# A change to a kernel

A Trainium2 kernel in raw Bass. Each change is traced through the code before it is run; then its result is given, and at the end why.

## The inputs

From the reference program:

~~~python
kernel_name = 'mk_sandwich_d1_jaxref_r4_b998a3'
~~~

The reference program's inputs, by name, type and shape:

~~~text
L0_attn_x: float32 [2, 2048, 256]
L0_attn_in_proj_W: float32 [2048, 256]
L0_attn_in_proj_b: float32 [2048]
L0_attn_conv_w: float32 [512, 4]
L0_attn_conv_b: float32 [512]
L0_attn_dyn_W: float32 [96, 512]
L0_attn_dyn_b: float32 [96]
L0_attn_dt_c: float32 [32]
L0_attn_selB_W: float32 [64, 512]
L0_attn_selC_W: float32 [64, 512]
L0_attn_seldt_W: float32 [32, 512]
L0_attn_beta_W: float32 [32, 512]
L0_attn_beta_b: float32 [32]
L0_attn_rg_W: float32 [32, 512]
L0_attn_rg_b: float32 [32]
L0_attn_ug_W: float32 [32, 512]
L0_attn_ug_b: float32 [32]
L0_attn_Q_W: float32 [1024, 512]
L0_attn_out_W: float32 [256, 512]
L0_attn_D: float32 [512]
L0_attn_rms_w: float32 [256]
L0_attn_gn_w: float32 [512]
L0_attn_gn_b: float32 [512]
L0_ffn_Wr: float32 [256, 8]
L0_ffn_W1: float32 [8, 256, 1024]
L0_ffn_b1: float32 [8, 1024]
L0_ffn_W2: float32 [8, 1024, 256]
L0_ffn_b2: float32 [8, 256]
~~~

## The kernel

This version passes the check below. Parts that the changes do not touch are left out, as marked.

~~~python
from contextlib import ExitStack
import concourse.bass as bass
from concourse import mybir
F32 = mybir.dt.float32
U32 = mybir.dt.uint32
ALU = mybir.AluOpType
ACT = mybir.ActivationFunctionType
AX = mybir.AxisListType
P = 128
B, S, DM, DI, H, HD = 2, 2048, 256, 512, 32, 16
L = S // P
KM, KI = DM // P, DI // P
NCH = S // 512
NSM = 11
E, FF = 8, 1024
FT = FF // P
# ... lines 17 to 22 stand in the diff
def build(nc, x, wv, wz, wk, wq, wsm, wo, cols, bk_row, bsm_row, dtc_row, rope, ident_d, group_d,
          wr, w1, b1, w2, b2, out):
    with ExitStack() as ctx:
        def sb(name, shape, dt=F32):
            return ctx.enter_context(nc.sbuf_tensor(name, shape, dt))
        def sem(name):
            return ctx.enter_context(nc.semaphore(name))
        kz = sb("kz", [P, 17408])
        uT = sb("uT", [P, KI * S])
        xnT = sb("xnT", [P, KM, S])
# ... lines 33 to 35 left out
        coef = sb("coef", [P, 11 * 512])
        work = sb("work", [P, 7680])
        col = sb("col", [P, NCOL])
        bk_s = sb("bk_s", [1, 2 * DI])
        bsm_s = sb("bsm_s", [P, NSM * H])
        dtc_s = sb("dtc_s", [P, H])
        ident = sb("ident", [P, P])
# ... lines 43 to 51 left out
        ps = ctx.enter_context(nc.psum_tensor("ps", [P, 8, 512], F32))
# ... lines 53 to 60 left out
        y_tok = kz[:, 5120:13312].rearrange("p (j n) -> p j n", j=L)
        hid = kz[:, 3072:5120]
        x2T = kz[:, 5120:9216].rearrange("p (k t) -> p k t", k=KM)
        x1_back = kz[:, 5120:9216].rearrange("p (j d) -> p j d", j=L)
        w1_r = [kz[:, 9216 + 1024 * r:9728 + 1024 * r].rearrange("p (k n) -> p k n", k=KM) for r in range(WR)]
# ... lines 66 to 72 stand in the diff
        x_in = uT[:, 0:L * DM].rearrange("p (j d) -> p j d", j=L)
        x_c = uT[:, L * DM:2 * L * DM].rearrange("p (j d) -> p j d", j=L)
        x_re = coef[:, 0:L * DM].rearrange("p (j d) -> p j d", j=L)
        x1_tok = x_re
        wv_s = wshare[:, 0:KM * DI].rearrange("p (k n) -> p k n", k=KM)
        wsm_s = wshare[:, KM * DI:KM * DI + KI * NSM * H].rearrange("p (k n) -> p k n", k=KI)
        wk_s = wshare[:, 2560:4608].rearrange("p (k i n) -> p k i n", k=KM, i=2)
        wq_s = wshare[:, 0:4096].rearrange("p (k i n) -> p k i n", k=KI, i=2)
        cf = coef[:].rearrange("p (q j h) -> p q j h", q=11, j=L)
        G_, H_, RHO, CV, CVS = 0, 4, 8, 9, 10
# ... lines 83 to 86 left out
        mv = small[:, 96:128].rearrange("p (j s) -> p j s", s=2)
        mean1, rs1 = small[:, 128:144], small[:, 144:160]
        t0, t1, t2 = small[:, 160:176], small[:, 176:192], small[:, 192:208]
# ... lines 90 to 98 left out
        b1_s = small[:, 400:416].rearrange("p (e f) -> p e f", e=2)
        spc = small[:, 416:448]
        sp_t = small[:, 448:480]
        rs2, m2 = small[:, 480:496], small[:, 496:512]
# ... lines 103 to 109 stand in the diff
        wk_loaded = sem("wk_loaded")
        eb_loaded = sem("eb_loaded")
        w_loaded = [sem(f"w_loaded{r}") for r in range(WR)]
        k_stored = [sem(f"k_stored{r}") for r in range(KR1)]
# ... lines 114 to 122 left out
        x1_stored = sem("x1_stored")
        x1_loaded = sem("x1_loaded")
        k_ready = sem("k_ready")
        out_stored = sem("out_stored")
# ... lines 127 to 132 stand in the diff
        u_ready = sem("u_ready")
        sm_ready = sem("sm_ready")
# ... lines 135 to 140 stand in the diff
        kq_ready = sem("kq_ready")
        kq_used = sem("kq_used")
        ut_ready = sem("ut_ready")
# ... lines 144 to 176 left out
        consts_loaded = sem("consts_loaded")
# ... lines 178 to 191 left out
        def HS(n):
            return work[:, n * 512:(n + 1) * 512].rearrange("p (j h) -> p j h", j=L)
        block = ctx.enter_context(nc.Block())
        @block.sync
        def _(sp):
            def load(dst, src):
                sp.dma_start(dst, src).then_inc(consts_loaded, 16)
# ... lines 199 to 205 stand in the diff
                sp.dma_start(wv_s, wv.rearrange("(k p) n -> p k n", p=P)).then_inc(wa_loaded, 16)
# ... lines 207 to 214 stand in the diff
                chosen = []
                for e in range(2):
                    ex = sp.value_load(idx[0:1, e:e + 1], min_val=0, max_val=E - 1)
                    chosen.append(ex)
                    sp.dma_start(b1_s[:, e], b1[bass.ds(ex, 1)].rearrange("e p f -> p (e f)")
                                 ).then_inc(eb_loaded, 16)
                    sp.dma_start(b2_s[:, e], b2[bass.ds(ex, 1)].to_broadcast([P, DM])).then_inc(eb_loaded, 16)
                return chosen
            def load_pairs(b, chosen, first, last):
                for p in range(first, last):
                    if p >= WR:
                        sp.wait_ge(d_done, b * NF + 2 * (p - WR) + 2)
                    f = 2 * (p % FT)
                    ex, f = chosen[f // FT], f % FT
                    sp.dma_start(w1_r[p % WR], w1[bass.ds(ex, 1)].rearrange("e (k p) n -> p (e k) n", p=P)
                                 [:, :, f * P:(f + 2) * P]).then_inc(w_loaded[p % WR], 16)
                    sp.dma_start(w2_r[p % WR], w2[bass.ds(ex, 1)].rearrange("e (f p) n -> p (e f) n", p=P)
                                 [:, f:f + 2, :]).then_inc(w_loaded[p % WR], 16)
            def pairs_for(units):
                return min(max((units - 1) // 2 + WR, WR), NF // 2)
            load_x(0)
            load(ident[:], ident_d[:])
            load(col[:], cols[:])
            load_wa(0)
            load(bk_s[:], bk_row[:])
            load(bsm_s[:], bsm_row.to_broadcast([P, NSM * H]))
            load(dtc_s[:], dtc_row.to_broadcast([P, H]))
            load(wz_s[:], wz.rearrange("(k p) n -> p k n", p=P))
# ... lines 243 to 258 stand in the diff
                        sp.dma_start(kap_d[L - 1 - i], kz[:, (i % KR1) * 1024:(i % KR1 + 1) * 1024]
                                     ).then_inc(k_stored[i % KR1], 16)
                    if b > 0:
                        load_pairs(b - 1, chosen, pairs_for(UNITS[i]), pairs_for(UNITS[i + 1]))
                sp.wait_ge(end_ready, b * 2 + 1)
                sp.dma_start(wq_s, wq.rearrange("(k p) i n -> p k i n", p=P)).then_inc(wq_loaded, 16)
                if b > 0:
                    load_pairs(b - 1, chosen, pairs_for(UNITS[L]), NF // 2)
                    sp.wait_ge(h_ready, b * NF)
                    sp.wait_ge(x1_stored, 16 * b)
                    sp.dma_start(x1_back, x1_d[:]).then_inc(x1_loaded, 16)
                    sp.wait_ge(d_done, b * NF)
                for j in range(3, L):
                    if b > 0 and j == 5:
                        sp.wait_ge(out_ready, b)
                        sp.dma_start(out[b - 1].rearrange("(c j) d -> c j d", j=L), x1_back).then_inc(out_stored, 16)
                    i = L - 1 - j
                    sp.wait_ge(k_stored[i % KR1], k_stored_count(b, i))
                    if j >= 5:
                        sp.wait_ge(yt_ready, b * L + j - 4)
                    slot = k2_slot(j)
                    sp.dma_start(kz[:, slot * 1024:(slot + 1) * 1024], kap_d[j]).then_inc(k_loaded[j % KR2], 16)
                sp.wait_ge(kq_used, 2 * L * b + 2 * L)
                sp.dma_start(x_re, x[b].rearrange("(c j) d -> c j d", j=L)).then_inc(xr_loaded, 16)
            chosen = choose_experts(B - 1)
            load_pairs(B - 1, chosen, 0, NF // 2)
            sp.wait_ge(out_ready, B)
            sp.dma_start(out[B - 1].rearrange("(c j) d -> c j d", j=L), x1_tok).then_inc(out_stored, 16)
            sp.wait_ge(out_stored, 16 * B)
        @block.tensor
        def _(pe):
            mm, tr = nc.tensor.matmul, nc.tensor.transpose
            def normed_x(b):
                for j in range(L):
# ... lines 293 to 306 stand in the diff
                        t = mm(ps[:, i % 4, :], wv_s[:, k, g * P:(g + 1) * P], xnT[:, k, n * 512:(n + 1) * 512],
# ... lines 308 to 319 stand in the diff
                if i >= 2:
                    pe.wait_ge(ut_used, 2 * L * b + i - 1)
                if i == L:
                    pe.wait_ge(mt_ready, b * 2 + 2)
                for g in range(KI):
                    t = tr(ps[:, (2 if i < L else 4) + i % 2, g * P:(g + 1) * P], uT3[:, g, j * P:(j + 1) * P], ident[:])
                t.then_inc(ut_ready, 1)
            def keys(b):
                pe.wait_ge(v_done, b * NV + KI * NCH)
                pe.wait_ge(wk_loaded, b * 16 + 16)
                for i in range(L):
                    j = L - 1 - i
                    token_u(b, i, j)
                    if i >= 1:
                        pe.wait_ge(kq_used, 2 * L * b + i)
# ... lines 335 to 342 left out
            def turn_ends(b):
                pe.wait_ge(kq_used, 2 * L * b + L)
# ... lines 345 to 361 left out
            def turn_y(b, j):
                pe.wait_ge(kq_used, 2 * L * b + L + j + 1)
# ... lines 364 to 372 left out
            def queries(b):
# ... lines 374 to 376 left out
                for j in range(L):
                    if j + 1 < L:
                        token_u(b, L + j + 1, j + 1)
                    if j >= 2:
                        pe.wait_ge(kq_used, 2 * L * b + L + j - 1)
# ... lines 382 to 397 left out
            def gates_and_output(b):
                pe.wait_ge(kq_used, 2 * L * b + 2 * L)
                pe.wait_ge(ut_used, 2 * L * b + 2 * L)
                def z(n):
                    for g in range(KI):
                        i = n * KI + g
                        if i >= 4:
                            pe.wait_ge(sz_ready, b * NV + i - 3)
# ... lines 406 to 410 left out
                for n in range(NCH):
                    if n + 1 < NCH:
                        z(n + 1)
                    pe.wait_ge(y2_ready, b * NV + (n + 1) * KI)
# ... lines 415 to 430 left out
            def router(b):
# ... lines 432 to 437 left out
                mm(ps[:, 7, 0:2], onerow[:], wrow[:, 0:2], start=True, stop=True).then_inc(wb_ready, 1)
            def experts(b, first, last):
                def up(i):
                    f = i % (2 * FT)
                    p, r, n = i // 2, i // 2 % WR, i // (2 * FT)
                    if i == 0:
                        pe.wait_ge(eb_loaded, b * 64 + 64)
                    pe.wait_ge(w_loaded[r], 32 * (b * (NF // 2 // WR) + p // WR + 1))
                    if i >= 2:
                        pe.wait_ge(h_done, b * NF + i - 1)
                    for k in range(KM):
                        t = mm(ps[:, 4 + i % 2, :], w1_r[r][:, k, (f % 2) * P:(f % 2 + 1) * P],
                               x2T[:, k, n * 512:(n + 1) * 512], start=(k == 0), stop=(k == KM - 1))
                    t.then_inc(h_ready, 1)
                def down(i):
                    f = i % (2 * FT)
                    p, r, n = i // 2, i // 2 % WR, i // (2 * FT)
                    pe.wait_ge(h_done, b * NF + i + 1)
                    pe.wait_ge(w2s_ready, b * (NF // 2) + p + 1)
                    if f == 0 and n > 0:
                        pe.wait_ge(f_used, b * NCH + n)
                    for q in range(4):
                        t = mm(ps[:, 6 + q // 2, (q % 2) * DM:(q % 2 + 1) * DM], hbuf(i)[:, q * P:(q + 1) * P],
                               w2_r[r][:, f % 2, :], start=(f == 0 and q % 2 == 0), stop=(f == 2 * FT - 1),
                               skip_group_check=True)
                    t.then_inc(d_done, 1)
                for i in range(first, last):
                    up(i)
                    if i >= 1:
                        down(i - 1)
                if last == NF:
                    down(NF - 1)
            pe.wait_ge(consts_loaded, 16 * 9)
            pe.wait_ge(const_ready, 1)
            for b in range(B):
# ... lines 473 to 475 left out
                if b > 0:
                    pe.wait_ge(sm_done, b * L + L)
# ... lines 478 to 480 left out
                if b > 0:
                    experts(b - 1, UNITS[L], NF)
                    pe.wait_ge(f_used, b * NCH)
# ... lines 484 to 490 left out
        def _(act):
            n_chain = [0]
            af = nc.scalar.activation
            def link(ins):
                n_chain[0] += 1
                ins.then_inc(act_chain, 1)
                act.wait_ge(act_chain, n_chain[0])
            def root(b, k, dst, src, eps):
                act.wait_ge(st_vec, b * 5 + k)
                af(dst, src, ACT.Sqrt, bias=eps).then_inc(st_act, 1)
            def normed_x(b):
                root(b, 1, t1, mv[:, :, 1], eps5)
# ... lines 503 to 541 stand in the diff
                    act.wait_ge(end_turned, b * 2 + o + 1)
                    for i in range(3):
                        t = af(mt[:, :, o, :, i].rearrange("p c g -> p g c"),
                               ps[:, (3 * o + i) % 4, :].rearrange("p (g c) -> p g c", g=KI), ACT.Copy)
                    t.then_inc(mt_ready, 1)
                if b > 0:
                    experts(b - 1, UNITS[L], NF)
                    last_root(b - 1)
                    act.wait_ge(out_stored, 16 * b)
                for j in range(L):
                    act.wait_ge(yt_ready, b * L + j + 1)
                    af(y_tok[:, j], ps[:, 6 + j % 2, :], ACT.Copy).then_inc(yt_done, 1)
            def gates_and_norms(b):
                root(b, 3, gt, gt, eps5)
                act.wait_ge(xr_loaded, b * 16 + 16)
                for n in range(NCH):
                    for g in range(KI):
                        i = n * KI + g
                        act.wait_ge(z_ready, b * NV + i + 1)
                        if i >= 2:
                            act.wait_ge(y2_ready, b * NV + i - 1)
# ... lines 563 to 567 left out
                        af(yn, yn, ACT.Identity, scale=gA[:, g:g + 1], bias=gB[:, g:g + 1]).then_inc(yn_ready, 1)
# ... lines 569 to 588 left out
            def router(b):
                act.wait_ge(idx_ready, b + 1)
                af(wrow[:, 2:3], wrow[:, 3:4], ACT.Exp).then_inc(st_act, 1)
            def experts(b, first, last):
                def evict(n):
                    act.wait_ge(d_done, b * NF + (n + 1) * 2 * FT)
                    for q in range(2):
                        t = af(r_tok[:, 4 * n + 2 * q:4 * n + 2 * q + 2, :],
                               ps[:, 6 + q, :].rearrange("p (j d) -> p j d", j=2), ACT.Copy)
                    t.then_inc(f_used, 1)
                for i in range(first, last):
                    f = i % (2 * FT)
                    p, r, n = i // 2, i // 2 % WR, i // (2 * FT)
                    if i == 0:
                        act.wait_ge(eb_loaded, b * 64 + 64)
                        act.wait_ge(wbc_ready, b + 1)
                    if i % 2 == 0:
                        act.wait_ge(w_loaded[r], 32 * (b * (NF // 2 // WR) + p // WR + 1))
                        af(w2_r[r], w2_r[r], ACT.Copy, scale=wbc[:, f // FT:f // FT + 1]).then_inc(w2s_ready, 1)
                    act.wait_ge(h_ready, b * NF + i + 1)
                    if i >= 4:
                        act.wait_ge(d_done, b * NF + i - 3)
                    af(hbuf(i), ps[:, 4 + i % 2, :], ACT.Gelu, bias=b1_s[:, f // FT, f % FT:f % FT + 1]
                       ).then_inc(h_done, 1)
                    if f == 0 and n > 0:
                        evict(n - 1)
                if last == NF:
                    evict(NCH - 1)
            def last_root(b):
                act.wait_ge(fin_vec, b + 1)
                af(t1, mv[:, :, 1], ACT.Sqrt, bias=eps5).then_inc(fin_act, 1)
                act.wait_ge(fin_ln, b + 1)
                for j in range(L):
                    af(r_tok[:, j], r_tok[:, j], ACT.Identity, scale=rs2[:, j:j + 1], bias=nb[:, j:j + 1]
# ... lines 623 to 634 stand in the diff
            experts(B - 1, 0, NF)
            last_root(B - 1)
        @block.vector
        def _(dve):
            n_chain = [0]
            v = nc.vector
            def link(ins):
                n_chain[0] += 1
                ins.then_inc(vec_chain, 1)
                dve.wait_ge(vec_chain, n_chain[0])
            tt, tsc = v.tensor_tensor, v.tensor_scalar
            def stt(o, a, s1, c, op0, op1):
                return v.scalar_tensor_tensor(out=o, in0=a, scalar=s1, in1=c, op0=op0, op1=op1)
            MUL, ADD, SUB, MAX = ALU.mult, ALU.add, ALU.subtract, ALU.max
            def after(n):
                dve.wait_ge(vec_chain, n)
            def mark(ins):
                n_chain[0] += 1
                ins.then_inc(vec_chain, 1)
                return n_chain[0]
            def stats(j, src):
                return mark(v.bn_stats(st6[:, j, :], src))
            def moments(seen):
# ... lines 658 to 665 left out
                mark(tsc(mean, mean, 0.5, None, MUL))
                after(d)
                return stt(var, var, 1.0 / DM, dd, MUL, ADD)
            def inverse_std(b, k, seen):
                moments(seen).then_inc(st_vec, 1)
                dve.wait_ge(st_vec, b * 5 + k)
                dve.wait_ge(st_act, b * 6 + k)
# ... lines 673 to 680 stand in the diff
                dve.wait_ge(st_act, b * 6 + 1)
                link(v.reciprocal(rs1, t1))
                link(tt(t0, rs1, rs1, MUL))
                tt(t0, t0, mv[:, :, 1], MUL).then_inc(st_vec, 1)
                dve.wait_ge(st_vec, b * 5 + 2)
# ... lines 686 to 807 stand in the diff
                return ap.unsqueeze(len(ap.shape)).to_broadcast([*ap.shape, HD])
            def pass_1(b):
                X = tmp[:, 0:2048].rearrange("p (a i n) -> p a i n", a=2, i=2)
# ... lines 811 to 815 left out
                def rotate(i, a):
# ... lines 817 to 822 left out
                    else:
                        tt(by_head(R[:, 1], 1), K, wide(cf[:, G_ + 2:G_ + 4, L - 1 - i]), MUL).then_inc(kq_used, 1)
                def rotated(i):
                    after(at["r0"])
                    dve.wait_ge(kq_used, 2 * L * b + i + 1)
# ... lines 828 to 830 left out
                def value(i):
# ... lines 832 to 834 left out
                    tt(by_head(vs[i % 2], 0), by_head(ps[:, 2 + i % 2, :], 0), wide(cf[:, CVS, L - 1 - i]), MUL).then_inc(ut_used, 1)
# ... lines 836 to 885 left out
            def chunk_scan(b):
                ef = endf[:].rearrange("p (o a c h) -> p o a c h", o=2, a=2, c=3)
# ... lines 888 to 894 left out
                prod = small[:, 520:544].rearrange("p (o g i) -> p o g i", o=2, g=KI)
# ... lines 896 to 903 left out
            def pass_2(b):
# ... lines 905 to 910 left out
                def value(j):
# ... lines 912 to 914 left out
                    tt(by_head(vh, 0), by_head(ps[:, 4 + j % 2, :], 0), wide(cf[:, CV, j]), MUL).then_inc(ut_used, 1)
# ... lines 916 to 921 left out
                def query(j):
                    after(at["o"])
                    dve.wait_ge(kq_ready, 2 * L * b + L + j + 1)
                    tt(k2(j), X[:, :, 0], ps[:, 2 * (j % 2):2 * (j % 2) + 2, :], MUL).then_inc(kq_used, 1)
# ... lines 926 to 964 left out
                dve.wait_ge(kq_used, 2 * L * b + 2 * L)
# ... lines 966 to 970 left out
            def group_norm(b):
# ... lines 972 to 980 left out
                tt(gt, gsb[:, :, 1], gt, SUB).then_inc(st_vec, 1)
# ... lines 982 to 986 left out
                tt(gB, col[:, C_GB:C_GB + KI], gB, SUB).then_inc(gn_ready, 1)
            def residual(b, n):
                for j in range(4 * n, 4 * n + 4):
                    dve.wait_ge(xl_ready, b * L + j + 1)
                    dve.wait_ge(o_ready, b * L + j + 1)
                    tt(r_tok[:, j], r_tok[:, j], ps[:, 4 + j % 2, 0:DM], ADD).then_inc(o_used, 1)
                    if j > 0:
                        dve.wait_ge(o_used, b * L + j)
                        seen = stats(j - 1, r_tok[:, j - 1])
                if n == NCH - 1:
                    dve.wait_ge(o_used, b * L + L)
                    seen = stats(L - 1, r_tok[:, L - 1])
                return seen
            def gates_and_norms(b):
                def gated(i):
                    return work[:, 1024 + (i % 2) * 512:1536 + (i % 2) * 512]
                def gate(i):
                    n, g = i // KI, i % KI
                    dve.wait_ge(yn_ready, b * NV + i + 1)
                    if i >= 2:
                        dve.wait_ge(y2_ready, b * NV + i - 1)
# ... lines 1008 to 1010 left out
                def skip(i):
                    n, g = i // KI, i % KI
                    stt(y2(n)[:, g, :], uT3[:, g, n * 512:(n + 1) * 512], col[:, C_D + g:C_D + g + 1], gated(i), MUL, ADD).then_inc(y2_ready, 1)
# ... lines 1014 to 1034 left out
            def router(b):
                dve.wait_ge(x2t_done, b * L + L)
                link(v.tensor_reduce(pooled, pool_j, AX.X, ADD))
                tsc(pooled, pooled, 1.0 / S, None, MUL).then_inc(pooled_ready, 1)
# ... lines 1039 to 1043 left out
                tt(wrow[:, 3:4], mx8[:, 1:2], mx8[:, 0:1], SUB).then_inc(idx_ready, 1)
# ... lines 1045 to 1051 left out
                v.tensor_copy(wbc, ps[:, 7, 0:2]).then_inc(wbc_ready, 1)
                dve.wait_ge(wbc_ready, b + 1)
            def expert_norm(b):
# ... lines 1055 to 1059 left out
                for j in range(L):
                    dve.wait_ge(f_used, b * NCH + j // 4 + 1)
# ... lines 1062 to 1070 left out
                stt(nb, mv[:, :, 0], -1.0, rs2, MUL, MUL).then_inc(fin_ln, 1)
# ... lines 1072 to 1076 left out
                t.then_inc(out_ready, 1)
                dve.wait_ge(out_ready, b + 1)
            link(v.memset(eps5, 1e-5))
            link(v.memset(eps6, 1e-6))
# ... lines 1081 to 1087 stand in the diff
                heads(b)
                pass_1(b)
                chunk_scan(b)
                if b > 0:
# ... lines 1092 to 1103 left out
def kernel(**inputs):
# ... lines 1105 to 1107 left out
    t = {k.replace("L0_attn_", "a_").replace("L0_ffn_", "f_"): np.asarray(v) for k, v in inputs.items()}
    W, bias = t["a_in_proj_W"], t["a_in_proj_b"]
    def by_component(w):
        return np.moveaxis(w.reshape(-1, 2, w.shape[-1]), 1, 0)
    def tiles(v):
        return v.reshape(-1, P).T
# ... lines 1114 to 1122 stand in the diff
        x=t["a_x"],
        wv=W[3 * DI:].T, wz=W[:DI].T,
        wk=by_component(W[DI:3 * DI]).transpose(2, 0, 1), wq=by_component(t["a_Q_W"]).transpose(2, 0, 1),
        wsm=wsm, wo=t["a_out_W"].T,
        cols=np.concatenate([cw, tiles(t["a_conv_b"]), tiles(bias[3 * DI:]), tiles(bias[:DI]), tiles(t["a_D"]),
# ... lines 1128 to 1138 left out
~~~

## The check

Each version is built for the chip and then run in the instruction-level simulator with its race detector on. The run must end, and the outputs must be finite and agree with the reference within bounds. A version can fail by a data race, a semaphore race, a deadlock, NaN or inf, wrong values, a read of memory that it has not written, or a refusal by the build. The simulator fills memory that was never written with NaN and refuses most reads of bytes that still belong to an earlier tile.

## Change 1, to the kernel above

~~~diff
--- before.py
+++ after.py
@@ -17,6 +17,7 @@
 NV = KI * NCH
 NF = NCH * 2 * FT
 KR1, KR2, WR = 3, 5, 4
+UH = 5
 UNITS = [14 + 9 * i // 4 for i in range(L + 1)]
 C_CW, C_CB, C_BV, C_BZ, C_D, C_GW, C_GB, C_RMS = 0, 16, 20, 24, 28, 32, 36, 40
 NCOL = 42
@@ -66,7 +67,9 @@
         w2_r = [kz[:, 9728 + 1024 * r:10240 + 1024 * r].rearrange("p (f n) -> p f n", f=2) for r in range(WR)]
         r_tok = kz[:, 13312:17408].rearrange("p (j d) -> p j d", j=L)
         VB = 19 * P
-        vbuf = [work[:, i * VB:(i + 1) * VB].rearrange("p (j c) -> p j c", c=P) for i in range(2)]
+        vbuf = [v.rearrange("p (j c) -> p j c", c=P) for v in
+                (work[:, 0:VB], work[:, VB:2 * VB], work[:, 2 * VB:3 * VB], kz[:, 0:VB])]
+        NORD = (3, 0, 1, 2)
         sall = coef[:].rearrange("p (q j h) -> p q j h", q=NSM, j=L)
         sall_j = coef[:].rearrange("p (q j h) -> p j q h", q=NSM, j=L)
         uT3 = uT[:].rearrange("p (g t) -> p g t", g=KI)
@@ -103,7 +106,7 @@
         one_c = small[:, 512:513]
         dd, nb = small[:, 544:560], small[:, 560:576]
         nb1 = mean1
-        x_loaded = sem("x_loaded")
+        x_loaded = [sem(f"x_loaded{q}") for q in range(4)]
         xr_loaded = sem("xr_loaded")
         wa_loaded = sem("wa_loaded")
         wq_loaded = sem("wq_loaded")
@@ -127,6 +130,7 @@
         xc_ready = sem("xc_ready")
         xt_ready = sem("xt_ready")
         xt_done = sem("xt_done")
+        xt_copied = sem("xt_copied")
         v_ready = sem("v_ready")
         v_done = sem("v_done")
         conv_done = sem("conv_done")
@@ -135,6 +139,7 @@
         sm_done = sem("sm_done")
         hd_vec = sem("hd_vec")
         hd_act = sem("hd_act")
+        sp_ready = sem("sp_ready")
         st_vec = sem("st_vec")
         st_act = sem("st_act")
         rope_loaded = sem("rope_loaded")
@@ -199,7 +204,9 @@
             def load_x(b):
                 if b > 0:
                     sp.wait_ge(y2_ready, b * NV)
-                sp.dma_start(x_in, x[b].rearrange("(c j) d -> c j d", j=L)).then_inc(x_loaded, 16)
+                for q in range(4):
+                    sp.dma_start(x_in[:, 4 * q:4 * q + 4], x[b].rearrange("(c j) d -> c j d", j=L)[:, 4 * q:4 * q + 4]
+                                 ).then_inc(x_loaded[q], 16)
             def load_wa(b):
                 if b > 0:
                     sp.wait_ge(kq_ready, b * 2 * L)
@@ -207,8 +214,7 @@
                 sp.dma_start(wsm_s, wsm.rearrange("(k p) n -> p k n", p=P)).then_inc(wa_loaded, 16)
                 sp.dma_start(wk_s, wk.rearrange("(k p) i n -> p k i n", p=P)).then_inc(wk_loaded, 16)
             def load_rope(b):
-                if b > 0:
-                    sp.wait_ge(kq_used, b * 2 * L)
+                sp.wait_ge(conv_done, b * NV + NV)
                 sp.dma_start(HS(14), rope[:]).then_inc(rope_loaded, 16)
             def choose_experts(b):
                 sp.wait_ge(idx_ready, b + 1)
@@ -243,16 +249,17 @@
             load(wo_s[:], wo.rearrange("(k p) n -> p k n", p=P))
             load(wr_s[:], wr.rearrange("(k p) n -> p k n", p=P))
             load(group[:], group_d[:])
-            load_rope(0)
             for b in range(B):
                 if b > 0:
                     load_wa(b)
-                    load_rope(b)
                     load_x(b)
                     sp.wait_ge(x1_ready, b * L)
                     sp.dma_start(x1_d[:], x1_tok).then_inc(x1_stored, 16)
                     chosen = choose_experts(b - 1)
-                    load_pairs(b - 1, chosen, 0, pairs_for(UNITS[0]))
+                    load_pairs(b - 1, chosen, 0, WR)
+                load_rope(b)
+                if b > 0:
+                    load_pairs(b - 1, chosen, WR, pairs_for(UNITS[0]))
                 for i in range(L):
                     if i < L - 3:
                         sp.wait_ge(k_ready, b * L + i + 1)
@@ -293,14 +300,16 @@
                     pe.wait_ge(xc_ready, b * L + j + 1)
                     if j >= 2:
                         pe.wait_ge(xt_done, b * L + j - 1)
+                        pe.wait_ge(xt_copied, b * L + j - 1)
                     for k in range(KM):
                         t = tr(ps[:, 4 + j % 2, k * P:(k + 1) * P], x_c[:, j, k * P:(k + 1) * P], ident[:])
                     t.then_inc(xt_ready, 1)
             def values(b):
                 pe.wait_ge(wa_loaded, b * 32 + 32)
                 pe.wait_ge(xt_done, b * L + L)
+                pe.wait_ge(xt_copied, b * L + L)
                 for i in range(KI * NCH):
-                    g, n = i // NCH, i % NCH
+                    n, g = NORD[i // KI], i % KI
                     if i >= 4:
                         pe.wait_ge(v_done, b * NV + i - 3)
                     for k in range(KM):
@@ -308,12 +317,12 @@
                                start=(k == 0), stop=(k == KM - 1))
                     t.then_inc(v_ready, 1)
             def head_projections(b):
-                pe.wait_ge(u_ready, b * KI + KI)
                 for j in range(L):
-                    if j >= 2:
-                        pe.wait_ge(sm_done, b * L + j - 1)
+                    pe.wait_ge(u_ready, b * NV + KI * (j // 4 + 1))
+                    if j >= 4:
+                        pe.wait_ge(sm_done, b * L + j - 3)
                     for k in range(KI):
-                        t = mm(ps[:, 6 + j % 2, 0:NSM * H], uT3[:, k, j * P:(j + 1) * P], wsm_s[:, k, :],
+                        t = mm(ps[:, 4 + j % 4, 0:NSM * H], uT3[:, k, j * P:(j + 1) * P], wsm_s[:, k, :],
                                start=(k == 0), stop=(k == KI - 1))
                     t.then_inc(sm_ready, 1)
             def token_u(b, i, j):
@@ -503,39 +512,43 @@
                 root(b, 2, t1, t0, eps6)
                 for j in range(L):
                     act.wait_ge(xt_ready, b * L + j + 1)
-                    for k in range(KM):
-                        t = af(xnT[:, k, j * P:(j + 1) * P], ps[:, 4 + j % 2, k * P:(k + 1) * P], ACT.Copy,
-                               scale=col[:, C_RMS + k:C_RMS + k + 1])
-                    t.then_inc(xt_done, 1)
+                    af(xnT[:, 0, j * P:(j + 1) * P], ps[:, 4 + j % 2, 0:P], ACT.Copy,
+                       scale=col[:, C_RMS:C_RMS + 1]).then_inc(xt_done, 1)
             def values_and_u(b):
-                for g in range(KI + 1):
-                    if g < KI:
-                        if g >= 2:
-                            act.wait_ge(conv_done, b * KI + g - 1)
-                        for n in range(NCH):
-                            i = g * NCH + n
-                            act.wait_ge(v_ready, b * NV + i + 1)
-                            af(vbuf[g % 2][:, 3 + 4 * n:7 + 4 * n, :],
-                               ps[:, i % 4, :].rearrange("p (j c) -> p j c", c=P),
-                               ACT.Identity, bias=col[:, C_BV + g:C_BV + g + 1]).then_inc(v_done, 1)
-                    if g >= 1:
-                        act.wait_ge(conv_done, b * KI + g)
-                        af(uT3[:, g - 1, :], uT3[:, g - 1, :], ACT.Silu).then_inc(u_ready, 1)
+                for i in range(NV):
+                    n, g = NORD[i // KI], i % KI
+                    act.wait_ge(v_ready, b * NV + i + 1)
+                    af(vbuf[g][:, 3 + 4 * n:7 + 4 * n, :],
+                       ps[:, i % 4, :].rearrange("p (j c) -> p j c", c=P),
+                       ACT.Identity, bias=col[:, C_BV + g:C_BV + g + 1]).then_inc(v_done, 1)
+                for i in range(NV):
+                    n, g = i // KI, i % KI
+                    act.wait_ge(conv_done, b * NV + i + 1)
+                    ug = uT3[:, g, n * 512:(n + 1) * 512]
+                    af(ug, ug, ACT.Silu).then_inc(u_ready, 1)
+            def fixed_steps():
+                link(af(sp_t, dtc_s[:], ACT.Abs))
+                link(af(sp_t, sp_t, ACT.Exp, scale=-1.0))
+                af(sp_t, sp_t, ACT.Ln, bias=one_c).then_inc(sp_ready, 1)
             def heads(b):
+                both = work[:, 0:1024]
+                act.wait_ge(sm_done, b * L + L)
+                link(af(both, coef[:, 0:1024], ACT.Abs))
+                link(af(both, both, ACT.Exp, scale=-1.0))
+                af(both, both, ACT.Ln, bias=one_c).then_inc(hd_act, 1)
                 act.wait_ge(hd_vec, b * 5 + 1)
-                for t, src in ((HS(0), sall[:, 0]), (HS(1), sall[:, 3]), (sp_t, dtc_s[:])):
-                    link(af(t, src, ACT.Abs))
-                    link(af(t, t, ACT.Exp, scale=-1.0))
-                    af(t, t, ACT.Ln, bias=one_c).then_inc(hd_act, 1)
+                af(HS(4), HS(3), ACT.Abs).then_inc(hd_act, 1)
                 af(sall[:, 8:11], sall[:, 8:11], ACT.Sigmoid).then_inc(hd_act, 1)
                 act.wait_ge(hd_vec, b * 5 + 2)
-                af(HS(4), HS(3), ACT.Abs).then_inc(hd_act, 1)
+                af(HS(9), HS(9), ACT.Ln).then_inc(hd_act, 1)
                 act.wait_ge(hd_vec, b * 5 + 3)
-                af(HS(9), HS(9), ACT.Ln).then_inc(hd_act, 1)
+                af(work[:, 13 * 512:15 * 512], work[:, 10 * 512:12 * 512], ACT.Sqrt).then_inc(hd_act, 1)
                 act.wait_ge(hd_vec, b * 5 + 4)
                 af(HS(9), HS(9), ACT.Tanh, scale=0.5).then_inc(hd_act, 1)
+                if b > 0:
+                    experts(b - 1, 0, UH)
                 act.wait_ge(hd_vec, b * 5 + 5)
-                af(work[:, 12 * 512:15 * 512], work[:, 9 * 512:12 * 512], ACT.Sqrt).then_inc(hd_act, 1)
+                af(HS(12), HS(9), ACT.Sqrt).then_inc(hd_act, 1)
             def passes(b):
                 act.wait_ge(end_ready, b * 2 + 2)
                 for o in range(2):
@@ -623,12 +636,13 @@
                        ).then_inc(fn_ready, 1)
             act.wait_ge(consts_loaded, 16 * 9)
             act.wait_ge(const_ready, 1)
+            fixed_steps()
             for b in range(B):
                 normed_x(b)
                 values_and_u(b)
                 heads(b)
                 if b > 0:
-                    experts(b - 1, 0, UNITS[L])
+                    experts(b - 1, UH, UNITS[L])
                 passes(b)
                 gates_and_norms(b)
                 router(b)
@@ -673,8 +687,8 @@
                 link(v.reciprocal(rs2, t1))
                 stt(nb, mv[:, :, 0], -1.0, rs2, MUL, MUL).then_inc(ln_ready, 1)
             def normed_x(b):
-                dve.wait_ge(x_loaded, b * 16 + 16)
                 for j in range(L):
+                    dve.wait_ge(x_loaded[j // 4], b * 16 + 16)
                     seen = stats(j, x_in[:, j, :])
                 moments(seen).then_inc(st_vec, 1)
                 dve.wait_ge(st_vec, b * 5 + 1)
@@ -686,122 +700,181 @@
                 dve.wait_ge(st_act, b * 6 + 2)
                 link(v.reciprocal(t2, t1))
                 link(tt(t2, t2, rs1, MUL))
-                for j in range(L):
-                    tsc(x_c[:, j, :], x_in[:, j, :], mv[:, j, 0:1], t2[:, j:j + 1], SUB, MUL).then_inc(xc_ready, 1)
+                dve.wait_ge(consts_loaded, 16 * 9)
+                for j in range(L + 2):
+                    if j < L:
+                        tsc(x_c[:, j, :], x_in[:, j, :], mv[:, j, 0:1], t2[:, j:j + 1], SUB, MUL).then_inc(xc_ready, 1)
+                    if j >= 2:
+                        dve.wait_ge(xt_ready, b * L + j - 1)
+                        tsc(xnT[:, 1, (j - 2) * P:(j - 1) * P], ps[:, 4 + j % 2, P:2 * P],
+                            col[:, C_RMS + 1:C_RMS + 2], None, MUL).then_inc(xt_copied, 1)
                 link(stt(nb1, mv[:, :, 0], -1.0, rs1, MUL, MUL))
             def convolution(b):
+                def coeff(g, k):
+                    return col[:, C_CW + 4 * g + k:C_CW + 4 * g + k + 1]
+                def acc(n, g):
+                    return uT3[:, g, n * 512:(n + 1) * 512].rearrange("p (j c) -> p j c", c=P)
                 for g in range(KI):
-                    dve.wait_ge(v_done, b * NV + (g + 1) * NCH)
-                    V, acc = vbuf[g % 2], uT3[:, g, :].rearrange("p (j c) -> p j c", c=P)
-                    link(v.memset(V[:, 0:3, 0:1], 0.0))
-                    link(v.tensor_copy(V[:, 0:3, 1:P], V[:, L:L + 3, 0:P - 1]))
-                    w = lambda k: col[:, C_CW + 4 * g + k:C_CW + 4 * g + k + 1]
-                    link(tsc(acc, V[:, 3:19, :], w(3), col[:, C_CB + g:C_CB + g + 1], MUL, ADD))
-                    for k in (2, 1):
-                        link(stt(acc, V[:, k:k + L, :], w(k), acc, MUL, ADD))
-                    stt(acc, V[:, 0:L, :], w(0), acc, MUL, ADD).then_inc(conv_done, 1)
-                    dve.wait_ge(conv_done, b * KI + g + 1)
+                    mark(v.memset(vbuf[g][:, 0:3, 0:1], 0.0))
+                dve.wait_ge(v_done, b * NV + KI)
+                for g in range(KI):
+                    seen = mark(v.tensor_copy(vbuf[g][:, 0:3, 1:P], vbuf[g][:, L:L + 3, 0:P - 1]))
+                after(seen)
+                for n in range(NCH):
+                    dve.wait_ge(v_done, b * NV + (min(n + 2, NCH)) * KI)
+                    done = [mark(tsc(acc(n, g), vbuf[g][:, 3 + 4 * n:7 + 4 * n, :], coeff(g, 3),
+                                     col[:, C_CB + g:C_CB + g + 1], MUL, ADD)) for g in range(KI)]
+                    if n >= 2:
+                        head_tile(b, 4 * (n - 2))
+                    for k in (2, 1, 0):
+                        for g in range(KI):
+                            after(done[g])
+                            tap = stt(acc(n, g), vbuf[g][:, k + 4 * n:k + 4 * n + 4, :], coeff(g, k), acc(n, g), MUL, ADD)
+                            if k > 0:
+                                done[g] = mark(tap)
+                            else:
+                                tap.then_inc(conv_done, 1)
+                        if n >= 2:
+                            head_tile(b, 4 * (n - 2) + 3 - k)
+                for j in range(8, L):
+                    head_tile(b, j)
+            def head_tile(b, j):
+                if b > 0 and j == 0:
+                    dve.wait_ge(x1_stored, 16 * b)
+                dve.wait_ge(sm_ready, b * L + j + 1)
+                tt(sall_j[:, j], ps[:, 4 + j % 4, 0:NSM * H].rearrange("p (q h) -> p q h", q=NSM),
+                   bsm_s[:].rearrange("p (q h) -> p q h", q=NSM), ADD).then_inc(sm_done, 1)
             def heads(b):
-                if b > 0:
-                    dve.wait_ge(x1_stored, 16 * b)
-                for j in range(L):
-                    dve.wait_ge(sm_ready, b * L + j + 1)
-                    tt(sall_j[:, j], ps[:, 6 + j % 2, 0:NSM * H].rearrange("p (q h) -> p q h", q=NSM),
-                       bsm_s[:].rearrange("p (q h) -> p q h", q=NSM), ADD).then_inc(sm_done, 1)
-                    dve.wait_ge(sm_done, b * L + j + 1)
-                tt(HS(2), sall[:, 1], sall[:, 2], ADD).then_inc(hd_vec, 1)
-                dve.wait_ge(hd_vec, b * 5 + 1)
+                if b == 0:
+                    dve.wait_ge(sp_ready, 1)
+                    link(stt(spc, dtc_s[:], 0.0, sp_t, MAX, ADD))
+                dve.wait_ge(sm_done, b * L + L)
+                link(tt(HS(2), sall[:, 2], sall[:, 3], ADD))
                 dve.wait_ge(rope_loaded, b * 16 + 16)
                 tt(HS(3), HS(2), HS(14), ADD).then_inc(hd_vec, 1)
-                dve.wait_ge(hd_vec, b * 5 + 2)
-                dve.wait_ge(hd_act, b * 8 + 3)
-                link(stt(HS(0), sall[:, 0], 0.0, HS(0), MAX, ADD))
-                link(stt(HS(1), sall[:, 3], 0.0, HS(1), MAX, ADD))
-                link(stt(spc, dtc_s[:], 0.0, sp_t, MAX, ADD))
-                dve.wait_ge(hd_act, b * 8 + 4)
-                dve.wait_ge(hd_act, b * 8 + 5)
+                dve.wait_ge(hd_act, b * 7 + 1)
+                link(stt(work[:, 0:1024], coef[:, 0:1024], 0.0, work[:, 0:1024], MAX, ADD))
+                dve.wait_ge(hd_act, b * 7 + 2)
                 link(stt(HS(5), HS(4), 1e-4, HS(0), ADD, ADD))
                 link(v.reciprocal(HS(5), HS(5)))
                 link(tt(HS(5), HS(5), spc.unsqueeze(1).to_broadcast([P, L, H]), MUL))
                 link(tt(HS(5), HS(5), HS(1), ADD))
-                link(stt(HS(6), HS(5), 0.5, HS(0), MUL, MUL))
-                link(stt(HS(7), HS(5), 0.5, HS(3), MUL, MUL))
-                link(tt(HS(8), HS(6), HS(6), MUL))
-                link(tt(HS(2), HS(7), HS(7), MUL))
-                link(tsc(HS(4), HS(6), 1.0, None, ADD))
-                link(tt(HS(4), HS(4), HS(4), MUL))
-                link(tt(HS(4), HS(4), HS(2), ADD))
-                link(v.reciprocal(HS(4), HS(4)))
-                link(tsc(HS(5), HS(6), -1.0, None, ADD))
-                link(tt(HS(5), HS(5), HS(5), MUL))
-                link(tt(HS(5), HS(5), HS(2), ADD))
-                link(tt(HS(9), HS(5), HS(4), MUL))
+                a = mark(stt(HS(6), HS(5), 0.5, HS(0), MUL, MUL))
+                w = mark(stt(HS(7), HS(5), 0.5, HS(3), MUL, MUL))
+                after(a)
+                a1 = mark(tsc(HS(4), HS(6), 1.0, None, ADD))
+                after(w)
+                w2 = mark(tt(HS(2), HS(7), HS(7), MUL))
+                after(a1)
+                a1 = mark(tt(HS(4), HS(4), HS(4), MUL))
+                a2 = mark(tsc(HS(5), HS(6), -1.0, None, ADD))
+                after(a1)
+                det = mark(tt(HS(4), HS(4), HS(2), ADD))
+                after(a2)
+                a2 = mark(tt(HS(5), HS(5), HS(5), MUL))
+                after(det)
+                det = mark(v.reciprocal(HS(4), HS(4)))
+                after(a2)
+                a2 = mark(tt(HS(5), HS(5), HS(2), ADD))
+                aa = mark(tt(HS(8), HS(6), HS(6), MUL))
+                after(a2)
+                lam = mark(tt(HS(9), HS(5), HS(4), MUL))
+                after(aa)
+                aa = mark(tt(HS(8), HS(8), HS(2), ADD))
+                after(lam)
                 tsc(HS(9), HS(9), 1e-19, None, MAX).then_inc(hd_vec, 1)
-                dve.wait_ge(hd_vec, b * 5 + 3)
-                link(tt(HS(8), HS(8), HS(2), ADD))
-                link(tsc(HS(8), HS(8), -1.0, 1.0, MUL, ADD))
-                link(tt(HS(0), HS(8), HS(4), MUL))
-                link(tsc(HS(0), HS(0), 1e-16, None, ADD))
-                link(stt(HS(1), HS(7), 2.0, HS(4), MUL, MUL))
+                after(aa)
+                aa = mark(tsc(HS(8), HS(8), -1.0, 1.0, MUL, ADD))
+                s_ = mark(stt(HS(1), HS(7), 2.0, HS(4), MUL, MUL))
+                after(aa)
+                c_ = mark(tt(HS(0), HS(8), HS(4), MUL))
+                after(s_)
+                s2 = mark(tt(HS(3), HS(1), HS(1), MUL))
+                after(c_)
+                c_ = mark(tsc(HS(0), HS(0), 1e-16, None, ADD))
+                dve.wait_ge(hd_act, b * 7 + 3)
+                mark(v.tensor_copy(HS(11), sall[:, 8]))
+                after(c_)
                 link(tt(HS(10), HS(0), HS(0), MUL))
-                link(tt(HS(3), HS(1), HS(1), MUL))
-                link(tt(HS(10), HS(10), HS(3), ADD))
-                link(v.tensor_copy(HS(11), sall[:, 8]))
-                dve.wait_ge(hd_act, b * 8 + 6)
+                tt(HS(10), HS(10), HS(3), ADD).then_inc(hd_vec, 1)
+                dve.wait_ge(hd_vec, b * 5 + 2)
+                dve.wait_ge(hd_act, b * 7 + 4)
                 tt(HS(9), HS(9), sall[:, 9], MUL).then_inc(hd_vec, 1)
-                dve.wait_ge(hd_vec, b * 5 + 4)
-                dve.wait_ge(hd_act, b * 8 + 7)
-                link(tsc(HS(4), HS(9), -1.0, 1.0, MUL, ADD))
-                link(v.reciprocal(HS(4), HS(4)))
-                link(stt(HS(9), HS(9), -2.0, HS(4), MUL, MUL))
+                vp, sbeta, rho = HS(12), HS(14), cf[:, RHO]
+                dve.wait_ge(hd_act, b * 7 + 5)
+                link(v.reciprocal(HS(5), HS(13)))
+                link(tt(HS(10), HS(10), HS(5), MUL))
+                link(tt(HS(10), HS(10), HS(13), ADD))
+                link(tsc(rho, HS(10), 0.5, None, MUL))
+                dve.wait_ge(hd_act, b * 7 + 6)
+                t = mark(tsc(HS(4), HS(9), -1.0, 1.0, MUL, ADD))
+                after(t - 1)
+                n_ = mark(tt(HS(10), rho, HS(5), MUL))
+                after(t)
+                t = mark(v.reciprocal(HS(4), HS(4)))
+                after(n_)
+                n_ = mark(tsc(HS(10), HS(10), -1.0, 2.0, MUL, ADD))
+                after(t)
+                t = mark(stt(HS(9), HS(9), -2.0, HS(4), MUL, MUL))
+                after(n_)
+                n_ = mark(tt(HS(5), HS(5), HS(10), MUL))
+                after(t)
                 tsc(HS(9), HS(9), 1e-6, None, MAX).then_inc(hd_vec, 1)
-                dve.wait_ge(hd_vec, b * 5 + 5)
-                dve.wait_ge(hd_act, b * 8 + 8)
-                vp, rho, sbeta = HS(12), HS(13), HS(14)
-                link(v.reciprocal(HS(5), rho))
-                link(tt(HS(10), HS(10), HS(5), MUL))
-                link(tt(HS(10), HS(10), rho, ADD))
-                link(tsc(rho, HS(10), 0.5, None, MUL))
-                link(tt(HS(10), rho, HS(5), MUL))
-                link(tsc(HS(10), HS(10), -1.0, 2.0, MUL, ADD))
-                link(tt(HS(5), HS(5), HS(10), MUL))
-                link(v.tensor_copy(cf[:, RHO], rho))
-                link(tt(HS(2), vp, sbeta, MUL))
-                link(tt(cf[:, CV], HS(2), sall[:, 10], MUL))
-                link(tt(HS(0), HS(0), HS(5), MUL))
-                link(tt(HS(1), HS(1), HS(5), MUL))
-                link(v.tensor_copy(work[:, 3072:3584 + 512].rearrange("p (q j h) -> p q j h", q=2, j=L)[:, :, 0], work[:, 0:1024].rearrange("p (q j h) -> p q j h", q=2, j=L)[:, :, 0]))
+                after(n_)
+                mark(tt(HS(0), HS(0), HS(5), MUL))
+                seen = mark(tt(HS(1), HS(1), HS(5), MUL))
+                E_ = work[:, 3072:4608].rearrange("p (j q h) -> p j q h", j=L, q=3)
+                rest = HS(3)
+                two = work[:, 1024:1152].rearrange("p (k e h) -> p k e h", k=2, e=2)
+                def pair(j):
+                    e = E_[:, j, 0:2, :]
+                    return bass.AP(e.tensor, e.offset, [list(e.ap[0]), [H, 2], [H, 2], [1, H]])
+                def turnby(j):
+                    return work[:, 0:1024].rearrange("p (k j h) -> p k j h", k=2, j=L)[:, :, j].unsqueeze(2).to_broadcast([P, 2, 2, H])
+                r = mark(v.memset(rest[:, L - 1], 1.0))
+                after(seen)
+                mark(v.tensor_copy(E_[:, 0, 0], HS(0)[:, 0]))
+                mark(v.tensor_copy(E_[:, 0, 1], HS(1)[:, 0]))
+                e = mark(tsc(E_[:, 0, 2], HS(0)[:, 0], -1.0, None, MUL))
                 for j in range(1, L):
-                    o = work[:, 3072:4096].rearrange("p (q j h) -> p q j h", q=2, j=L)
-                    prod = work[:, 1024:1088].rearrange("p (q h) -> p q h", q=2)
-                    link(tt(prod, o[:, :, j - 1], HS(0)[:, j:j + 1].to_broadcast([P, 2, H]), MUL))
-                    link(tt(HS(3)[:, 0], o[:, 1, j - 1], HS(1)[:, j], MUL))
-                    link(tt(HS(3)[:, 1], o[:, 0, j - 1], HS(1)[:, j], MUL))
-                    link(tt(o[:, 0, j], prod[:, 0], HS(3)[:, 0], SUB))
-                    link(tt(o[:, 1, j], prod[:, 1], HS(3)[:, 1], ADD))
-                C, Sn = HS(6), HS(7)
-                link(v.memset(HS(8)[:, L - 1], 1.0))
-                for j in range(L - 1, 0, -1):
-                    link(tt(HS(8)[:, j - 1], HS(8)[:, j], rho[:, j], MUL))
-                link(tt(cf[:, CVS], cf[:, CV], HS(8), MUL))
-                link(tt(HS(5)[:, 0], HS(8)[:, 0], rho[:, 0], MUL))
-                link(tt(HS(2), sbeta, sall[:, 5], MUL))
-                link(tt(HS(3), sbeta, sall[:, 6], MUL))
-                link(tt(cf[:, G_ + 0], C, HS(2), MUL))
-                link(stt(cf[:, G_ + 1], Sn, -1.0, HS(3), MUL, MUL))
-                link(tt(cf[:, G_ + 2], Sn, HS(2), MUL))
-                link(tt(cf[:, G_ + 3], C, HS(3), MUL))
-                link(tt(cf[:, H_ + 1], Sn, sall[:, 4], MUL))
-                link(tt(cf[:, H_ + 0], C, sall[:, 4], MUL))
-                link(stt(cf[:, H_ + 2], Sn, -1.0, sall[:, 7], MUL, MUL))
-                link(tt(cf[:, H_ + 3], C, sall[:, 7], MUL))
+                    after(r)
+                    r = mark(tt(rest[:, L - 1 - j], rest[:, L - j], rho[:, L - j], MUL))
+                    after(e)
+                    p = mark(tt(two, pair(j - 1), turnby(j), MUL))
+                    after(p)
+                    mark(tt(E_[:, j, 0:2], two[:, 0], two[:, 1], SUB))
+                    e = mark(tt(E_[:, j, 2], two[:, 1, 0], two[:, 0, 0], SUB))
+                C, Sn = E_[:, :, 0], E_[:, :, 1]
+                after(e)
+                whole = mark(tt(HS(10)[:, 0], rest[:, 0], rho[:, 0], MUL))
+                q0 = mark(tt(HS(0), sbeta, sall[:, 5], MUL))
+                q1 = mark(tt(HS(1), sbeta, sall[:, 6], MUL))
+                mark(tt(cf[:, H_ + 1], Sn, sall[:, 4], MUL))
+                after(q1)
+                mark(tt(cf[:, G_ + 0], C, HS(0), MUL))
+                mark(stt(cf[:, G_ + 1], Sn, -1.0, HS(1), MUL, MUL))
+                mark(tt(cf[:, G_ + 2], Sn, HS(0), MUL))
+                h1 = mark(tt(cf[:, G_ + 3], C, HS(1), MUL))
+                after(h1 - 4)
+                mark(tt(cf[:, H_ + 0], C, sall[:, 4], MUL))
+                h2 = mark(stt(cf[:, H_ + 2], Sn, -1.0, sall[:, 7], MUL, MUL))
+                dve.wait_ge(hd_act, b * 7 + 7)
+                c1 = mark(tt(HS(2), vp, sbeta, MUL))
+                after(h2)
+                mark(tt(cf[:, H_ + 3], C, sall[:, 7], MUL))
+                after(c1)
+                c1 = mark(tt(cf[:, CV], HS(2), sall[:, 10], MUL))
                 ef = endf[:].rearrange("p (q c h) -> p q c h", q=4, c=3)
-                link(v.tensor_copy(ef[:, 0, 2], C[:, L - 1]))
-                link(v.tensor_copy(ef[:, 3, 2], C[:, L - 1]))
-                link(v.tensor_copy(ef[:, 1, 2], Sn[:, L - 1]))
-                link(tsc(ef[:, 2, 2], Sn[:, L - 1], -1.0, None, MUL))
+                mark(v.tensor_copy(ef[:, 0, 2], C[:, L - 1]))
+                mark(v.tensor_copy(ef[:, 3, 2], C[:, L - 1]))
+                mark(v.tensor_copy(ef[:, 1, 2], Sn[:, L - 1]))
+                e = mark(tsc(ef[:, 2, 2], Sn[:, L - 1], -1.0, None, MUL))
+                after(c1)
+                mark(tt(cf[:, CVS], cf[:, CV], rest, MUL))
+                after(e)
                 for c in range(2):
-                    link(tt(ef[:, :, c], ef[:, :, 2], HS(5)[:, 0:1].to_broadcast([P, 4, H]), MUL))
+                    e = mark(tt(ef[:, :, c], ef[:, :, 2], HS(10)[:, 0:1].to_broadcast([P, 4, H]), MUL))
+                after(e)
             def by_head(ap, n):
                 return ap.rearrange("p i (h d) -> p i h d", h=H) if n else ap.rearrange("p (h d) -> p h d", h=H)
             def wide(ap):
@@ -1081,7 +1154,6 @@
             link(v.memset(one_c, 1.0))
             v.memset(onerow[:], 1.0).then_inc(const_ready, 1)
             dve.wait_ge(const_ready, 1)
-            dve.wait_ge(consts_loaded, 16 * 9)
             for b in range(B):
                 normed_x(b)
                 convolution(b)
@@ -1114,9 +1186,9 @@
     cw = t["a_conv_w"].reshape(KI, P, 4).transpose(1, 0, 2).reshape(P, 16)
     dyn, dynb = t["a_dyn_W"], t["a_dyn_b"]
     sb_, sc_ = by_component(t["a_selB_W"]), by_component(t["a_selC_W"])
-    wsm = np.concatenate([dyn, t["a_seldt_W"], sc_[0], sb_[0], sb_[1], sc_[1], t["a_beta_W"], t["a_rg_W"],
+    wsm = np.concatenate([dyn[:H], t["a_seldt_W"], dyn[H:], sc_[0], sb_[0], sb_[1], sc_[1], t["a_beta_W"], t["a_rg_W"],
                           t["a_ug_W"]], 0).T
-    bsm = np.concatenate([dynb, np.zeros(5 * H, np.float32), t["a_beta_b"], t["a_rg_b"], t["a_ug_b"]])
+    bsm = np.concatenate([dynb[:H], np.zeros(H, np.float32), dynb[H:], np.zeros(4 * H, np.float32), t["a_beta_b"], t["a_rg_b"], t["a_ug_b"]])
     freq = (np.float32(1.0) / np.float32(10000.0) ** (np.arange(H, dtype=np.float32) / np.float32(H))).astype(np.float32)
     pos = np.arange(S, dtype=np.float32).reshape(P, L)
     arrays = dict(
~~~

### Trace

1. Hunks in order.
- Constants: UH=5.
- `vbuf` becomes four buffers: work 0:2432, 2432:4864, 4864:7296 and kz 0:2432. NORD=(3,0,1,2).
- Semaphores: `x_loaded` becomes four; `xt_copied` and `sp_ready` are new.
- SP: x in quarters. Rope load (HS(14), work 7168:7680) now waits `conv_done`. Expert pairs are split around it.
- PE: transposes (banks 4, 5) also wait `xt_copied`. Values go chunk by chunk. Head projections use banks 4..7.
- ACT: copies only half 0 of each transpose, Silu per chunk, `fixed_steps`, seven `hd_act` increments, `experts(b - 1, 0, UH)` inside `heads`.
- DVE: copies half 1 of each transpose, interleaved convolution and `head_tile`, `heads` rewritten from `link` to `mark`/`after`.
- Host: wsm and bsm columns permuted.

2. x quarters. Tiles j=0, 7, 15 wait `x_loaded[0]`, `[1]`, `[3]` at 16b+16. Each semaphore has one DMA per batch, so no other DMA can fill its count. Closed.

3. Transposes. At loop trip j=2, DVE waits `xt_ready` b·16+1 and reads bank 4, P:2P, which is tile 0. At j=17 it waits 16 and reads bank 5, tile 15. PE rewrites a bank after both `xt_done` and `xt_copied` reach j-1. Values wait for both at L. However, ACT reads `ps[:, 4 + j % 2, 0:P]` while DVE reads `ps[:, 4 + j % 2, P:2 * P]`, both released by the same `xt_ready`. The Trainium skill's PSUM page says two engines on one bank and quadrant collide, reads against reads included. No line orders these two. On silicon that is a hazard; whether the checker counts two reads is not settled by the printed lines.

4. Values and convolution. `v_done` 4 means chunk 3 (rows 15..18) is in. The halo copy takes rows 16..18 shifted by one column. Chunk 0 waits 8, chunk 1 waits 12, chunks 2 and 3 wait 16. Chunk 0 taps read rows 0..6, chunk 3 rows 12..18. Each tap waits `after(done[g])`. Is the in-place Silu safe? ACT waits `conv_done` i+1, and both sides count n outermost and g inside. Yes.

5. Does `head_tile` deadlock inside the convolution? At n=2, tile 0 needs `sm_ready` 1. That needs `u_ready` 4, hence `conv_done` 4, already given at n=0. At n=3, tiles 4..7 need chunk 1. Tiles 8..15 come last. PE reuses bank 4 at j=4 after `sm_done` 1. No cycle.

6. Rope overlaps vbuf[2] in 7168:7296. SP waits `conv_done` b·16+16, so all reads there are over. For b=0 nothing SP does earlier depends on the heads. For b=1 pairs 0..3 are issued before that wait. ACT units 0..4 need pairs 0..2 only. Unit 4 waits `d_done` 1 of the batch, and PE's expert work needs no later DVE step in the printed code; its exact call line is left out. hid starts at kz 3072, beyond vbuf[3].

7. Constants. DVE's moved `consts_loaded` wait precedes its first use of `col`. Nine `load` calls still match 16*9. spc is written once, at small 416:448, and no printed line reuses it.

8. Column permutation. q0 = dyn[:H], q1 = seldt, q2 and q3 = the rest of dyn. The bias has H zeros at q1 and 4H at q4..q7. HS(2) adds q2 and q3, and the joint softplus takes q0 and q1. Consistent.

9. `hd_vec`: HS(3)=1, clipped HS(9)=2, HS(10)=3, HS(9) times gate=4, final HS(9)=5. `hd_act`: softplus 1, Abs 2, Sigmoid 3, Ln 4, Sqrt of 10/11 5, Tanh 6, Sqrt into 12 7. Every wait names the right producer. HS(14) is overwritten after rope was read.

10. Recurrence. `pair` gives (C,S),(S,-C), and `turnby` gives c', s'. The difference is (Cc'-Ss', Sc'+Cs'), and the third column is Ss'-Cc' = -C. `rest` runs from index 14 at j=1 to 0 at j=15. Values are right, and `after(p)`, `after(e)` cover reads and reuse of `two`.

11. Reuse in the middle of `heads`. `after(w)` stands before HS(5) is overwritten. `after(h1 - 4)` stands before cf 4 is overwritten, since the cf 5 operation reads sall 4. `after(h2)` stands before cf 7, whose old value h2 reads. These are waits for a read to end before a write.

12. Does every such place have one? `q0 = mark(tt(HS(0), sbeta, sall[:, 5], MUL))` reads coef column 5. Next comes q1, then `mark(tt(cf[:, H_ + 1], Sn, sall[:, 4], MUL))`, which writes cf 5, the same 512 elements. The last wait before it is `after(e)`, issued before q0. `after(q1)` comes only after the write, and q0 is never passed to `after`. In the old code `link` closed this pair. The Trainium skill describes the pipe's DRAIN as a start gap, not a data fence, and states no ordering for a write after an earlier read. So this pair has no semaphore order, in both batches.

13. Remainder. cf 6 is written after `after(q1)`. CV is written after sall 9 was used. CVS waits `after(c1)`. ef is scaled after `after(e)`. HS(10)[:, 0] is marked before that e. No further gap.

14. Weighing. Counts, addresses and arithmetic hold. Two places have accesses without an order: the read of sall 5 against the write of cf 5, on every schedule, and ACT and DVE together on banks 4 and 5, met earlier but only as two reads. Deadlock and wrong values look unlikely. The forecast is a report of unordered accesses, with a real chance that the detector accepts DVE queue order and shared reads.

Verdict before the run: it fails with a data race (chance of passing: 42 in 100).

### Result

The version failed with a data race.

~~~text
PsumBankConflict: PSUM bank conflict (core 0): Activation READ(ps) and the earlier DVE READ(ps) both use PSUM bank 4, partitions 0-31, and nothing orders them: the earlier instruction is DVE instruction #35 and engine Activation is only synchronized with DVE instructions through #32.
Prior Instruction I-5252 : DVE TensorScalarPtr wait:S[xt_ready]>=1 out=[dt.float32@xnT_set+2048:[[4096, 128], [1, 128]]] in=[dt.float32@ps_set+2176:[[4096, 128], [1, 128]], dt.float32@col_set+41:[[42, 128], [1, 1]]] op0=AluOpType.mult reverse0=False op1=AluOpType.bypass reverse1=False apply_transpose=False is_tensor_scalar_addr=False is_scalar_tensor_tensor=False is_tensor_tensor_scan=False negate_second_output=False  update:S[xt_copied]++1
Current Instruction I-3960 : ACT Activation wait:S[xt_ready]>=1 out=[dt.float32@xnT_set:[[4096, 128], [1, 128]]] in=[dt.float32@ps_set+2048:[[4096, 128], [1, 128]], 0, dt.float32@col_set+40:[[42, 128], [1, 1]], 0] func=ActivationFunctionType.Copy  update:S[xt_done]++1
  Fi
~~~

## Trying a fix

Step 3 found this: bank 4 is read by DVE I-5252 (`xnT_set+2048`, `xt_copied`) and Activation I-3960 (`xt_done`), both released by `xt_ready` at 1. Waiting for `xt_done` orders them without relying on another bank. Step 12's `sall[:, 5]` gap is closed too. The message is cut.

~~~diff
--- before.py
+++ after.py
@@ -706,5 +706,5 @@
                         tsc(x_c[:, j, :], x_in[:, j, :], mv[:, j, 0:1], t2[:, j:j + 1], SUB, MUL).then_inc(xc_ready, 1)
                     if j >= 2:
-                        dve.wait_ge(xt_ready, b * L + j - 1)
+                        dve.wait_ge(xt_done, b * L + j - 1)
                         tsc(xnT[:, 1, (j - 2) * P:(j - 1) * P], ps[:, 4 + j % 2, P:2 * P],
                             col[:, C_RMS + 1:C_RMS + 2], None, MUL).then_inc(xt_copied, 1)
@@ -850,6 +850,6 @@
                 q0 = mark(tt(HS(0), sbeta, sall[:, 5], MUL))
                 q1 = mark(tt(HS(1), sbeta, sall[:, 6], MUL))
+                after(q1)
                 mark(tt(cf[:, H_ + 1], Sn, sall[:, 4], MUL))
-                after(q1)
                 mark(tt(cf[:, G_ + 0], C, HS(0), MUL))
                 mark(stt(cf[:, G_ + 1], Sn, -1.0, HS(1), MUL, MUL))
~~~

ACT finishes tile j-2 before DVE reads it, and PE refills that bank only after `xt_copied`, so ACT's next read there is ordered as well. ACT never waits for `xt_copied` directly, and PE needs only tile j-2, so no cycle arises. Moving `after(q1)` changes no mark count, and `h1 - 4` still names the `H_ + 1` write. The main risk is a hidden fault in batch 1, where several lines are left out; a pass is more likely than not. Chance of passing: 70 in 100.

The patched version passed the check.

The run confirms that waiting for `xt_done` ends the bank conflict; the patched version was not run on a chip. The patch cures the fault: ACT and DVE still share the work and can overlap on different tiles. It gives up reading both halves of one tile at once, which separate banks would allow. No run tested the `after(q1)` hunk alone, so it is not proven that the check would report that pair.

## Why change 1 failed

The deciding rule is in the Trainium skill's PSUM page and in the message: two engines on one bank and quadrant collide, two reads at disjoint columns included. A chip could be harmed too, whenever the two reads overlap in time: the page measured error 1004 and wrong data for overlapping reads by ACT and DVE. In the passing kernel ACT read both halves alone, so its queue kept them apart.

The trace in hindsight. The forecast was right, and step 3 decided it: it found the pair, the shared `xt_ready` and the rule. It left open whether the checker counts two reads; the message settles that it does. Step 14 ranked the bank conflict beside the `sall[:, 5]` read against the `cf[:, H_ + 1]` write, calling only the latter unordered "on every schedule"; the bank pair is just as unordered. The patched version does not have that second pair: `after(q1)` now precedes the write, and its count includes q0. Step 6 rested on a left-out `experts` call.

To carry over. When a change hands part of a PSUM tile's eviction to a second engine, check that the two engines read different banks or quadrants or are ordered by a semaphore; disjoint columns and read-only access do not suffice.
